# A change to a kernel

A Trainium2 kernel in raw Bass. Each change is traced through the code before it is run; then its result is given, and at the end why.

## The inputs

From the reference program:

~~~python
kernel_name = 'mk_dlrm_tower_d1_rec_r8_24e716'
~~~

The reference program's inputs, by name, type and shape:

~~~text
r_dense_features: float32 [512, 128]
ids: int32 [512, 26]
tbl_0: float32 [12500, 128]
tbl_1: float32 [1250, 128]
tbl_2: float32 [1250, 128]
tbl_3: float32 [1000, 128]
tbl_4: float32 [12500, 128]
tbl_5: float32 [125000, 128]
tbl_6: float32 [1250, 128]
tbl_7: float32 [12500, 128]
tbl_8: float32 [1250, 128]
tbl_9: float32 [1000, 128]
tbl_10: float32 [1000, 128]
tbl_11: float32 [1250, 128]
tbl_12: float32 [12500, 128]
tbl_13: float32 [12500, 128]
tbl_14: float32 [1250, 128]
tbl_15: float32 [1000, 128]
tbl_16: float32 [1000, 128]
tbl_17: float32 [1000, 128]
tbl_18: float32 [1250, 128]
tbl_19: float32 [12500, 128]
tbl_20: float32 [1250, 128]
tbl_21: float32 [1000, 128]
tbl_22: float32 [12500, 128]
tbl_23: float32 [12500, 128]
tbl_24: float32 [1000, 128]
tbl_25: float32 [1000, 128]
W_top1: float32 [607, 512]
b_top1: float32 [512]
W_top2: float32 [512, 256]
b_top2: float32 [256]
W_top3: float32 [256, 1]
~~~

## The kernel

This version passes the check below.

~~~python
from contextlib import ExitStack
import concourse.bass as bass
from concourse import mybir
F32 = mybir.dt.float32
F32R = mybir.dt.float32r
I32 = mybir.dt.int32
ALU = mybir.AluOpType
ACT = mybir.ActivationFunctionType
P = 128
SLOTS = 32
ONEHOT = [4, 10, 11, 16, 17, 18, 22, 25, 26]
GROUPS = [[(0, 4)], [(12, 4)], [(5, 4)], [(9, 1), (19, 3)], [(23, 2)]]
def features(group):
    return [f + k for f, n in group for k in range(n)]
ORDER = [
    "h h g0:0 h g1:0 h g2:0 h g3:0 h g4:0 h h h",
    "u0:0 g0:1 u1:0 g1-4:1 u0-1:1",
    "g0-1:2 x0 l0-1:0 g2:2 l2-3:0 g3:2 e0 g4:2 y0",
    "u0:2 x1 l0:1 u1:2 l1-3:1 g0:3 e1 g1:3 y1",
    "x2 l0-1:2 g2:3 l2-3:2 g3-4:3 u0:3 x3 u1:3 e2 l0-1:3 y2 l2-3:3 e3 y3",
]
def plan_steps():
    kinds = {"h": "hot", "g": "group", "u": "gram", "l": "l1", "e": "end", "y": "y", "x": "x"}
    steps, hots = [], 0
    for word in " ".join(ORDER).split():
        kind, what = word[0], word[1:]
        if kind == "h":
            steps.append(("hot", 0, hots))
            hots += 1
        elif kind in "xey":
            steps.append((kinds[kind], int(what)))
        else:
            what, _, tile = what.partition(":")
            first, _, last = what.partition("-")
            for n in range(int(first), int(last or first) + 1):
                steps.append((kinds[kind], int(tile), n))
    return steps
def dlrm_tower(nc, dense, ids, tables, w1, b1, w2, b2, w3, out):
    B, D = dense.shape
    NF = len(tables) + 1
    N1, N2 = w2.shape
    T = B // P
    NCOL = NF - 1
    NQ = (NCOL + 3) // 4
    GB = 4
    UG = 16
    GT = 2
    UB = GB * UG
    NU = P // UB
    GC = GT * NCOL
    BK = 512
    BG = UG // 2
    NG4 = P // GB
    assert BG * GC <= BK and B == BK
    NH = len(ONEHOT)
    R8 = 8
    RP = tables[ONEHOT[0] - 1].shape[0] // R8
    NG = len(GROUPS)
    NPAIR = NF * (NF - 1) // 2
    ND = 2
    ACT_CHUNKS = (3, 6)
    DVE_CHUNKS = tuple(c for c in range(R8) if c not in ACT_CHUNKS)
    OHB = 10
    RAW = 2
    SPLIT = 2
    gathered = [f for g in GROUPS for f in features(g) if f]
    assert D == P and N1 == BK and sorted(gathered + ONEHOT) == list(range(1, NF))
    assert all(tables[f - 1].shape[0] == R8 * RP for f in ONEHOT) and w1.shape[0] == 2 * D + NPAIR
    steps = plan_steps()
    banked = [s for s in steps if s[0] in ("hot", "group")]
    def bank_of(s):
        return banked.index(s) % 2
    def stored_by_act(s):
        return s[0] == "hot" or s[2] in ((1, 3, 4) if s[1] == 0 else (0, 2, 4))
    def stored_count(s):
        return sum(stored_by_act(b) == stored_by_act(s) for b in banked[:banked.index(s) + 1])
    def pair_row(i):
        return D + i * NF - i * (i + 1) // 2
    NB = N1 // P
    SPREAD = RP // 16 * 16
    KF = 4
    FOLDED_ONES = 3 * P // 4 + NF - 1 - 4 * KF
    ONES_AT = 32 * (NCOL % 4)
    def depth(k):
        return ONES_AT + 1 if k == NQ - 1 else P
    def folds():
        for r in range(4):
            at = P // 4 * r
            k, top = KF, 4 * KF + 1
            if r == 0:
                yield k, k + 1, at + top, NF - top, KF - 1, at
                yield k + 1, k + 2, at + top + 4, NF - top - 4, KF - 2, at
            else:
                yield k, k + 2, at + top, NF - top, KF - 2, at
            if 4 * (KF + 2) + r < NCOL:
                yield k + 2, k + 3, at + top + 8, NF - top - 8, KF - 3, at
    def fold_to(i):
        for k0, k1, src, _, to, at in folds():
            if k0 <= i // 4 < k1 and src // 32 == i % 4:
                return to + i // 4 - k0, at + 32 * (i % 4) + i + 1 - src
    assert all(m <= 4 * (to + k - k0) + at // 32 + 1 for k0, k1, _, m, to, at in folds() for k in range(k0, k1))
    PACKS = len(list(folds())) + 1
    def act_stores(q):
        return q >= 2
    with ExitStack() as ctx:
        def sb(name, shape, dt=F32):
            return ctx.enter_context(nc.sbuf_tensor(name, shape, dt))
        def sem(name):
            return ctx.enter_context(nc.semaphore(name))
        ids_i = sb("ids_i", [P, T, NF - 1], I32)
        ids_f = sb("ids_f", [P, T, NF - 1])
        ids_t = sb("ids_t", [NF - 1, B], F32R)
        x_rows = sb("x_rows", [P, T, D])
        rows = sb("rows", [P, T, len(gathered), D])
        emb_t = sb("emb_t", [P, T, P, SLOTS])
        x_t = sb("x_t", [P, T, P])
        z = sb("z", [P, 2, NQ, P])
        w_pair = sb("w_pair", [P, NQ, N1])
        w_fold = sb("w_fold", [P, KF, N1])
        w_x = sb("w_x", [P, N1])
        w_2 = sb("w_2", [P, N1 // P, N2])
        w_3 = sb("w_3", [P, N2 // P])
        b_2 = sb("b_2", [P, N2 // P])
        zeros = sb("zeros", [P, 1])
        ident = sb("ident", [P, P])
        ident_r = sb("ident_r", [NF - 1, NF - 1], F32R)
        row_i = sb("row_i", [P, R8], I32)
        row_no = sb("row_no", [P, R8])
        neg_row = sb("neg_row", [P, R8])
        tab = sb("tab", [P, RAW, R8, D])
        tab_hi = sb("tab_hi", [P, SPLIT, R8, D], F32R)
        tab_lo = sb("tab_lo", [P, SPLIT, R8, D], F32R)
        hot = sb("hot", [P, OHB, B], F32R)
        away = sb("away", [P, 2, B])
        h1_t = sb("h1_t", [P, 2, NB, P])
        w_xb = h1_t[:, 1].rearrange("p c b -> p (c b)")
        h2_t = sb("h2_t", [P, N2 // P, P])
        y = sb("y", [1, P, T])
        ps = ctx.enter_context(nc.psum_tensor("ps", [P, 8, BK], F32))
        ROT, GRAM, H = 0, 2, 6
        IDV, IDA = 6, 4
        ids_in = sem("ids_in")
        x_in = sem("x_in")
        tab_in = [sem(f"tab_in{n}") for n in range(NH)]
        w_pair_in = sem("w_pair_in")
        w_fold_in = sem("w_fold_in")
        folded = [sem(f"folded{t}") for t in range(ND)]
        w_x_in = sem("w_x_in")
        w_2_in = sem("w_2_in")
        small_in = sem("small_in")
        rows_in = [[sem(f"rows_in{t}_{g}") for g in range(NG)] for t in range(T)]
        y_out = sem("y_out")
        zeros_ready = sem("zeros_ready")
        w_pair_zeroed = sem("w_pair_zeroed")
        ident_zeroed = sem("ident_zeroed")
        ident_ready = sem("ident_ready")
        row_i_ready = sem("row_i_ready")
        row_no_ready = sem("row_no_ready")
        pads_ready = sem("pads_ready")
        ids_f_ready = sem("ids_f_ready")
        ids_t_ps = sem("ids_t_ps")
        ids_t_ready = sem("ids_t_ready")
        w_x_ready = sem("w_x_ready")
        ids_bc_dve = sem("ids_bc_dve")
        ids_bc_act = sem("ids_bc_act")
        hi_ready = sem("hi_ready")
        lo_ready = sem("lo_ready")
        hot_dve = sem("hot_dve")
        away_ready = sem("away_ready")
        hot_act = sem("hot_act")
        hot_used = sem("hot_used")
        group_ps = sem("group_ps")
        stored_dve = sem("stored_dve")
        stored_act = sem("stored_act")
        gram_ps = sem("gram_ps")
        z_dve = sem("z_dve")
        z_act = sem("z_act")
        l1_ps = sem("l1_ps")
        h1_ready = sem("h1_ready")
        l2_ps = sem("l2_ps")
        h2_act = sem("h2_act")
        h2_dve = sem("h2_dve")
        y_ps = sem("y_ps")
        y_ready = sem("y_ready")
        def wait_stored(eng, s):
            eng.wait_ge(stored_act if stored_by_act(s) else stored_dve, stored_count(s))
        def wait_z(eng, units):
            eng.wait_ge(z_act, units)
            eng.wait_ge(z_dve, units)
        def wait_z_free(eng, t):
            eng.wait_ge(l1_ps, (t - 1) * NB)
        def z_copies(t, u):
            bank = GRAM + 2 * (u % 2)
            for q in range(GB):
                for r in range(4):
                    nq = len(range(r, NCOL, 4))
                    own = q % GT * NCOL
                    src = ps[32 * q:32 * q + SLOTS, bank:bank + 2, 0:BG * GC].rearrange(
                        "p k (g c) -> p k c g", g=BG)[:, :, own + r:own + NCOL:4, :]
                    dst = z[32 * r:32 * r + SLOTS, t % 2, 0:nq, q * NG4 + u * UG:q * NG4 + (u + 1) * UG].rearrange(
                        "p n (k g) -> p k n g", k=2)
                    yield q, src, dst
        def h2_ps(m):
            return ps[:, H + m, BK - N2:BK - N2 + P]
        Y_PS = ps[:, H, BK - P:BK]
        def block_ps(t, c):
            return ps[:, (ROT if t == T - 1 else H) + c % 2, c // 2 * P:(c // 2 + 1) * P]
        def group_copies(s):
            _, t, g = s
            m = 0
            for f0, n in GROUPS[g]:
                src = ps[:, ROT + bank_of(s), m * P:(m + n) * P]
                if f0 == 0:
                    yield (x_t[:, t].rearrange("p (q g) -> p q g", q=GB), src[:, 0:P].rearrange("p (g q) -> p q g", q=GB))
                yield emb_t[:, t, :, f0:f0 + n], src.rearrange("p (f b) -> p b f", f=n)
                m += n
        block = ctx.enter_context(nc.Block())
        @block.sync
        def _(sp):
            sp.dma_start(ids_i[:], ids.rearrange("(p t) f -> p t f", p=P)).then_inc(ids_in, 16)
            def load_table(n):
                if n >= RAW:
                    sp.wait_ge(lo_ready, n - RAW + 1)
                lines = tables[ONEHOT[n] - 1].rearrange("(p c) d -> p c d", c=R8)
                for p0, p1 in ((0, SPREAD), (SPREAD, RP)):
                    sp.dma_start(tab[p0:p1, n % RAW], lines[p0:p1]).then_inc(tab_in[n], 16)
            def load_pairs(first, last):
                for i in range(first, last):
                    at = 32 * (i % 4)
                    sp.dma_start(w_pair[at + i + 1:at + NF, i // 4, :],
                                 w1[pair_row(i):pair_row(i) + NF - 1 - i, :]).then_inc(w_pair_in, 16)
            for n in range(3):
                load_table(n)
            sp.dma_start(w_x[:], w1[0:D, :]).then_inc(w_x_in, 16)
            sp.dma_start(w_xb, w1[D + NPAIR:, :]).then_inc(w_x_in, 16)
            load_table(3)
            sp.wait_ge(w_pair_zeroed, 1)
            load_pairs(0, 8)
            load_table(4)
            load_pairs(8, 16)
            load_table(5)
            load_pairs(16, NCOL)
            sp.dma_start(w_pair[ONES_AT:ONES_AT + 1, NQ - 1, :],
                         b1.rearrange("(a n) -> a n", a=1)).then_inc(w_pair_in, 16)
            load_table(6)
            sp.dma_start(w_2[:], w2.rearrange("(c p) n -> p c n", p=P)).then_inc(w_2_in, 16)
            with nc.allow_non_contiguous_dma(reason="two short columns"):
                sp.dma_start(b_2[:], b2.rearrange("(m p) -> p m", p=P)).then_inc(small_in, 16)
                sp.dma_start(w_3[:], w3.rearrange("(m p) a -> p (m a)", p=P)).then_inc(small_in, 16)
            load_table(7)
            sp.wait_ge(w_pair_in, 16 * (NCOL + 1))
            sp.dma_start(w_fold[:], w_pair[:, 0:KF, :]).then_inc(w_fold_in, 16)
            load_table(8)
            sp.wait_ge(w_fold_in, 16)
            for i in range(4 * KF, NCOL):
                k, at = fold_to(i)
                sp.dma_start(w_fold[at:at + NF - 1 - i, k, :],
                             w1[pair_row(i):pair_row(i) + NF - 1 - i, :]).then_inc(w_fold_in, 16)
            sp.dma_start(w_fold[FOLDED_ONES:FOLDED_ONES + 1, KF - 1, :],
                         b1.rearrange("(a n) -> a n", a=1)).then_inc(w_fold_in, 16)
            for t in range(ND):
                wait_z(sp, (t + 1) * NU)
                for k0, k1, src, m, to, at in folds():
                    sp.dma_start(z[at:at + m, t % 2, to:to + k1 - k0, :],
                                 z[src:src + m, t % 2, k0:k1, :]).then_inc(folded[t], 16)
                sp.dma_start(z[FOLDED_ONES:FOLDED_ONES + 1, t % 2, KF - 1, :],
                             z[ONES_AT:ONES_AT + 1, t % 2, NQ - 1, :]).then_inc(folded[t], 16)
            sp.wait_ge(y_ready, T)
            sp.dma_start(out.rearrange("b a -> a b"), y[:].rearrange("a p t -> a (p t)")).then_inc(y_out, 16)
            sp.wait_ge(y_out, 16)
        @block.gpsimd
        def _(pool):
            nc.gpsimd.memset(ident[:], 0.0).then_inc(ident_zeroed, 1)
            nc.gpsimd.iota(row_i[:], pattern=[[1, R8]], base=0, channel_multiplier=R8).then_inc(row_i_ready, 1)
            pool.wait_ge(ident_zeroed, 1)
            nc.gpsimd.affine_select(out=ident[:], in_=ident[:], compare_op=ALU.not_equal, fill=1.0, base=0,
                                    pattern=[[-1, P]], channel_multiplier=1).then_inc(ident_ready, 1)
            pool.wait_ge(ids_in, 16)
            for t in range(T):
                for g, group in enumerate(GROUPS):
                    fetched = [f for f in features(group) if f]
                    for n, f in enumerate(fetched):
                        if n == 0 and g:
                            pool.wait_ge(rows_in[t][g - 1], 16 * sum(a > 0 for a in features(GROUPS[g - 1])))
                        elif n == 0 and t:
                            pool.wait_ge(rows_in[t - 1][NG - 1], 16 * len(features(GROUPS[NG - 1])))
                        pool.indirect_dma_start(
                            out=rows[:, t, gathered.index(f), :], out_offset=None, in_=tables[f - 1],
                            in_offset=bass.IndirectOffsetOnAxis(ids_i[:, t, f - 1:f], 0),
                        ).then_inc(rows_in[t][g], 16)
        @block.scalar
        def _(act):
            act.dma_start(x_rows[:], dense.rearrange("(p t) d -> p t d", p=P)).then_inc(x_in, 16)
            act.wait_ge(zeros_ready, 1)
            nc.scalar.copy(w_pair[:].rearrange("p k n -> p (k n)"),
                           zeros[:].to_broadcast([P, NQ * N1])).then_inc(w_pair_zeroed, 1)
            def split_hi(n):
                act.wait_ge(tab_in[n], 32)
                if n >= SPLIT:
                    act.wait_ge(hot_used, (n - SPLIT + 1) * R8)
                nc.scalar.copy(tab_hi[0:RP, n % SPLIT], tab[0:RP, n % RAW]).then_inc(hi_ready, 1)
            def build_hots(n):
                act.wait_ge(ids_bc_act, n + 1)
                if n == 0:
                    act.wait_ge(row_no_ready, 1)
                for m, c in enumerate(ACT_CHUNKS):
                    a = n * len(ACT_CHUNKS) + m
                    if a >= 2:
                        act.wait_ge(hot_act, a - 1)
                    nc.scalar.activation(away[0:RP, a % 2], ps[0:RP, IDA + n % 2, :], ACT.Abs,
                                         bias=neg_row[0:RP, c:c + 1]).then_inc(away_ready, 1)
                for m, c in enumerate(ACT_CHUNKS):
                    a = n * len(ACT_CHUNKS) + m
                    k = n * R8 + c
                    act.wait_ge(away_ready, a + 1)
                    if k >= OHB:
                        act.wait_ge(hot_used, k - OHB + 1)
                    nc.scalar.activation(hot[0:RP, k % OHB], away[0:RP, a % 2], ACT.Relu, bias=1.0,
                                         scale=-1.0).then_inc(hot_act, 1)
            def store_hot(s):
                _, _, n = s
                act.wait_ge(hot_used, (n + 1) * R8)
                nc.scalar.copy(emb_t[:, :, :, ONEHOT[n]],
                               ps[:, ROT + bank_of(s), :].rearrange("p (t b) -> p t b", t=T)).then_inc(stored_act, 1)
            split_hi(0)
            build_hots(0)
            split_hi(1)
            for s in steps:
                if s[0] == "hot":
                    n = s[2]
                    if n + 1 < NH:
                        build_hots(n + 1)
                    store_hot(s)
                    if n + 2 < NH:
                        split_hi(n + 2)
                elif s[0] == "group" and stored_by_act(s):
                    act.wait_ge(group_ps, s[1] * NG + s[2] + 1)
                    copies = list(group_copies(s))
                    for dst, src in copies[:-1]:
                        nc.scalar.copy(dst, src)
                    nc.scalar.copy(*copies[-1]).then_inc(stored_act, 1)
                elif s[0] == "gram":
                    _, t, u = s
                    act.wait_ge(gram_ps, t * NU + u + 1)
                    if u == 0 and t >= 2:
                        wait_z_free(act, t)
                    for q, src, dst in z_copies(t, u):
                        if act_stores(q):
                            last = nc.scalar.copy(dst, src)
                    last.then_inc(z_act, 1)
                elif s[0] == "l1":
                    _, t, c = s
                    if c == 0 and t >= 2:
                        act.wait_ge(l2_ps, 2 * (t - 1))
                    act.wait_ge(l1_ps, t * NB + c + 1)
                    nc.scalar.activation(h1_t[:, t % 2, c], block_ps(t, c), ACT.Relu).then_inc(h1_ready, 1)
                elif s[0] == "end":
                    t = s[1]
                    if t == 0:
                        act.wait_ge(small_in, 32)
                    act.wait_ge(l2_ps, 2 * t + 1)
                    if t >= 1:
                        act.wait_ge(y_ps, t)
                    nc.scalar.activation(h2_t[:, 0], h2_ps(0), ACT.Relu, bias=b_2[:, 0:1]).then_inc(h2_act, 1)
                elif s[0] == "y":
                    t = s[1]
                    act.wait_ge(y_ps, t + 1)
                    nc.scalar.copy(y[:, :, t].rearrange("a (g q) -> a q g", q=GB),
                                   Y_PS[0:1].rearrange("a (q g) -> a q g", q=GB)).then_inc(y_ready, 1)
        @block.vector
        def _(dve):
            nc.vector.memset(zeros[:], 0.0).then_inc(zeros_ready, 1)
            nc.vector.memset(emb_t[:, 0:2, :, NF:], 0.0)
            dve.wait_ge(ids_in, 16)
            nc.vector.tensor_copy(ids_f[:], ids_i[:]).then_inc(ids_f_ready, 1)
            dve.wait_ge(ident_ready, 1)
            nc.vector.tensor_copy(ident_r[:], ident[0:NF - 1, 0:NF - 1])
            dve.wait_ge(row_i_ready, 1)
            nc.vector.tensor_scalar(neg_row[:], row_i[:], -1.0, None, ALU.mult)
            nc.vector.tensor_copy(row_no[:], row_i[:]).then_inc(row_no_ready, 1)
            dve.wait_ge(ids_t_ps, 1)
            nc.vector.tensor_copy(ids_t[:], ps[0:NF - 1, IDV + 1, :]).then_inc(ids_t_ready, 1)
            dve.wait_ge(row_no_ready, 1)
            def split_lo(n):
                dve.wait_ge(hi_ready, n + 1)
                nc.vector.tensor_tensor(tab_lo[0:RP, n % SPLIT], tab[0:RP, n % RAW], tab_hi[0:RP, n % SPLIT].bitcast(F32),
                                        ALU.subtract).then_inc(lo_ready, 1)
            def build_hots(n):
                dve.wait_ge(ids_bc_dve, n + 1)
                for m, c in enumerate(DVE_CHUNKS):
                    if m == 2:
                        split_lo(n)
                    k = n * R8 + c
                    if k >= OHB:
                        dve.wait_ge(hot_used, k - OHB + 1)
                    nc.vector.tensor_scalar(hot[0:RP, k % OHB], ps[0:RP, IDV + n % 2, :], row_no[0:RP, c:c + 1],
                                            None, ALU.is_equal).then_inc(hot_dve, 1)
            build_hots(0)
            for s in steps:
                if s[0] == "hot":
                    n = s[2]
                    if n + 1 < NH:
                        build_hots(n + 1)
                    else:
                        nc.vector.memset(emb_t[:, 2:, :, NF:], 0.0)
                        nc.vector.memset(z[ONES_AT:ONES_AT + 1, :, NQ - 1, :], 1.0).then_inc(pads_ready, 1)
                        dve.wait_ge(w_x_in, 32)
                        nc.vector.tensor_tensor(w_x[:], w_x[:], w_xb, ALU.add).then_inc(w_x_ready, 1)
                elif s[0] == "group" and not stored_by_act(s):
                    dve.wait_ge(group_ps, s[1] * NG + s[2] + 1)
                    copies = list(group_copies(s))
                    for dst, src in copies[:-1]:
                        nc.vector.tensor_copy(dst, src)
                    nc.vector.tensor_copy(*copies[-1]).then_inc(stored_dve, 1)
                elif s[0] == "gram":
                    _, t, u = s
                    dve.wait_ge(gram_ps, t * NU + u + 1)
                    if u == 0 and t >= 2:
                        wait_z_free(dve, t)
                    for q, src, dst in z_copies(t, u):
                        if not act_stores(q):
                            last = nc.vector.tensor_copy(dst, src)
                    last.then_inc(z_dve, 1)
                elif s[0] == "end":
                    t = s[1]
                    if t == 0:
                        dve.wait_ge(small_in, 32)
                    dve.wait_ge(l2_ps, 2 * t + 2)
                    if t >= 1:
                        dve.wait_ge(y_ps, t)
                    nc.vector.tensor_scalar(h2_t[:, 1], h2_ps(1), b_2[:, 1:2], 0.0, ALU.add, ALU.max).then_inc(h2_dve, 1)
        @block.tensor
        def _(pe):
            pe.wait_ge(ids_f_ready, 1)
            pe.wait_ge(ident_ready, 1)
            for t in range(T):
                last = nc.tensor.transpose(ps[0:NF - 1, IDV + 1, t * P:(t + 1) * P], ids_f[:, t], ident[:])
            last.then_inc(ids_t_ps, 1)
            def broadcast_ids(n):
                picks = ident_r[:, ONEHOT[n] - 1:ONEHOT[n]].to_broadcast([NF - 1, P])
                if n >= 2:
                    pe.wait_ge(hot_dve, (n - 1) * len(DVE_CHUNKS))
                nc.tensor.matmul(ps[:, IDV + n % 2, :], picks, ids_t[:], start=True, stop=True).then_inc(ids_bc_dve, 1)
                if n >= 2:
                    pe.wait_ge(hot_act, (n - 1) * len(ACT_CHUNKS))
                nc.tensor.matmul(ps[:, IDA + n % 2, :], picks, ids_t[:], start=True, stop=True).then_inc(ids_bc_act, 1)
            def wait_bank(s):
                k = banked.index(s)
                if k >= 2:
                    wait_stored(pe, banked[k - 2])
            def x_part(t, c):
                if t * NB + c >= 2:
                    pe.wait_ge(h1_ready, t * NB + c - 1)
                nc.tensor.matmul(block_ps(t, c), w_x[:, c * P:(c + 1) * P], x_t[:, t], start=True, stop=False)
            pe.wait_ge(ids_t_ready, 1)
            broadcast_ids(0)
            broadcast_ids(1)
            for s in steps:
                if s[0] == "hot":
                    n = s[2]
                    wait_bank(s)
                    pe.wait_ge(hi_ready, n + 1)
                    bank = ps[:, ROT + bank_of(s), :]
                    for c in range(R8):
                        if c in ACT_CHUNKS:
                            pe.wait_ge(hot_act, n * len(ACT_CHUNKS) + ACT_CHUNKS.index(c) + 1)
                        else:
                            pe.wait_ge(hot_dve, n * len(DVE_CHUNKS) + DVE_CHUNKS.index(c) + 1)
                        one_hot = hot[0:RP, (n * R8 + c) % OHB]
                        nc.tensor.matmul(bank, tab_hi[0:RP, n % SPLIT, c], one_hot, start=c == 0, stop=False)
                        if c == 0:
                            pe.wait_ge(lo_ready, n + 1)
                        nc.tensor.matmul(bank, tab_lo[0:RP, n % SPLIT, c], one_hot,
                                         start=False, stop=c == R8 - 1).then_inc(hot_used, 1)
                    if n + 2 < NH:
                        broadcast_ids(n + 2)
                elif s[0] == "group":
                    _, t, g = s
                    feats = features(GROUPS[g])
                    if 0 in feats:
                        pe.wait_ge(x_in, 16)
                    pe.wait_ge(rows_in[t][g], 16 * (len(feats) - (0 in feats)))
                    wait_bank(s)
                    for m, f in enumerate(feats):
                        src = rows[:, t, gathered.index(f), :] if f else x_rows[:, t]
                        last = nc.tensor.transpose(ps[:, ROT + bank_of(s), m * P:(m + 1) * P], src, ident[:])
                    last.then_inc(group_ps, 1)
                elif s[0] == "gram":
                    _, t, u = s
                    if u == 0:
                        if t == 0:
                            pe.wait_ge(pads_ready, 1)
                        for b in [("group", t, g) for g in range(NG)] + [("hot", 0, NH - 1)]:
                            wait_stored(pe, b)
                    k = t * NU + u
                    if k >= 2:
                        wait_z(pe, k - 1)
                    for g in range(UG):
                        bank, col = GRAM + 2 * (u % 2) + g // BG, g % BG * GC
                        for q in range(0, GB, GT):
                            b0 = u * UB + g * GB + q
                            last = nc.tensor.matmul(ps[32 * q:32 * (q + GT), bank, col:col + GC],
                                                    emb_t[:, t, b0:b0 + GT, :].rearrange("p b f -> p (b f)"),
                                                    emb_t[:, t, b0:b0 + GT, 0:NCOL], start=True, stop=True)
                    last.then_inc(gram_ps, 1)
                elif s[0] == "x":
                    t = s[1]
                    if t == 0:
                        pe.wait_ge(hot_dve, NH * len(DVE_CHUNKS))
                        pe.wait_ge(hot_act, NH * len(ACT_CHUNKS))
                        pe.wait_ge(w_x_ready, 1)
                        pe.wait_ge(w_fold_in, 16 * (NCOL - 4 * KF + 2))
                    if t == ND:
                        pe.wait_ge(w_pair_in, 16 * (NCOL + 1))
                    if 1 <= t < T - 1:
                        pe.wait_ge(y_ready, t)
                    x_part(t, 1)
                    x_part(t, 0)
                elif s[0] == "l1":
                    _, t, c = s
                    cols = slice(c * P, (c + 1) * P)
                    if c >= 2:
                        x_part(t, c)
                    elif c == 0 and t < ND:
                        pe.wait_ge(folded[t], 16 * PACKS)
                    elif c == 0:
                        wait_z(pe, (t + 1) * NU)
                    weights, nk = (w_fold, KF) if t < ND else (w_pair, NQ)
                    for k in range(nk):
                        last = nc.tensor.matmul(block_ps(t, c), weights[0:depth(k), k, cols], z[0:depth(k), t % 2, k, :],
                                                start=False, stop=k == nk - 1)
                    last.then_inc(l1_ps, 1)
                elif s[0] == "end":
                    t = s[1]
                    if t == 0:
                        pe.wait_ge(w_2_in, 16)
                    elif t == T - 1:
                        pe.wait_ge(y_ready, t)
                    for m in range(N2 // P):
                        for c in range(NB):
                            if m == 0:
                                pe.wait_ge(h1_ready, t * NB + max(c + 1, NB - 1))
                            last = nc.tensor.matmul(h2_ps(m), w_2[:, c, m * P:(m + 1) * P], h1_t[:, t % 2, c],
                                                    start=c == 0, stop=c == NB - 1)
                        last.then_inc(l2_ps, 1)
                elif s[0] == "y":
                    t = s[1]
                    if t == 0:
                        pe.wait_ge(small_in, 32)
                    pe.wait_ge(h2_act, t + 1)
                    nc.tensor.matmul(Y_PS, w_3[:, 0:1].to_broadcast([P, P]), h2_t[:, 0], start=True, stop=False)
                    pe.wait_ge(h2_dve, t + 1)
                    nc.tensor.matmul(Y_PS, w_3[:, 1:2].to_broadcast([P, P]), h2_t[:, 1], start=False, stop=True).then_inc(y_ps, 1)
def kernel(**inputs):
    import numpy as _np
    import concourse.bacc as _bacc
    from concourse import mybir as _mybir
    from concourse.bass_utils import run_bass_kernel_spmd as _run
    nc = _bacc.Bacc("TRN2", target_bir_lowering=False, num_devices=1)
    arrays, aps = {}, {}
    tables = [f"tbl_{n}" for n in range(26)]
    for name in ["r_dense_features", "ids", *tables, "W_top1", "b_top1", "W_top2", "b_top2", "W_top3"]:
        a = _np.ascontiguousarray(inputs[name])
        arrays[f"in_{name}_dram"] = a
        aps[name] = nc.dram_tensor(f"in_{name}_dram", a.shape, _mybir.dt.from_np(a.dtype), kind="ExternalInput").ap()
    out = nc.dram_tensor("out_dram", (inputs["r_dense_features"].shape[0], 1), F32, kind="ExternalOutput").ap()
    dlrm_tower(nc, aps["r_dense_features"], aps["ids"], [aps[n] for n in tables], aps["W_top1"], aps["b_top1"],
               aps["W_top2"], aps["b_top2"], aps["W_top3"], out)
    r = _run(nc, [arrays], core_ids=[0])
    return r.results[0]["out_dram"]
~~~

## The check

Each version is built for the chip and then run in the instruction-level simulator with its race detector on. The run must end, and the outputs must be finite and agree with the reference within bounds. A version can fail by a data race, a semaphore race, a deadlock, NaN or inf, wrong values, a read of memory that it has not written, or a refusal by the build. The simulator fills memory that was never written with NaN and refuses most reads of bytes that still belong to an earlier tile. The race detector takes semaphore waits and drains, with what follows from them, as order. Queue order serves between TensorE's matmuls and transposes, except in the row-tile case below; on another engine it does not order a compute instruction's write after an earlier compute instruction's read, whatever the distance. It also counts as data races, when nothing orders them, two engines on one PSUM bank and 32-partition quadrant, reads included; two matmuls from different row tiles of one tiling mode into one bank and quadrant; and two Pool instructions in which different Q7 cores both read or both write the same 16 partitions, the cores being counted from each operand's start partition. A wait on an engine's compute instruction covers its earlier compute instructions. Most reads of SBUF or PSUM bytes last written under another tensor's name are refused, padding included.

## Change 1, to the kernel above

~~~diff
--- before.py
+++ after.py
@@ -276,18 +276,17 @@
             nc.gpsimd.affine_select(out=ident[:], in_=ident[:], compare_op=ALU.not_equal, fill=1.0, base=0,
                                     pattern=[[-1, P]], channel_multiplier=1).then_inc(ident_ready, 1)
             pool.wait_ge(ids_in, 16)
+            fetched = []
             for t in range(T):
                 for g, group in enumerate(GROUPS):
-                    fetched = [f for f in features(group) if f]
-                    for n, f in enumerate(fetched):
-                        if n == 0 and g:
-                            pool.wait_ge(rows_in[t][g - 1], 16 * sum(a > 0 for a in features(GROUPS[g - 1])))
-                        elif n == 0 and t:
-                            pool.wait_ge(rows_in[t - 1][NG - 1], 16 * len(features(GROUPS[NG - 1])))
+                    for n, f in enumerate(k for k in features(group) if k):
+                        if len(fetched) >= 2:
+                            pool.wait_ge(*fetched[-2])
                         pool.indirect_dma_start(
                             out=rows[:, t, gathered.index(f), :], out_offset=None, in_=tables[f - 1],
                             in_offset=bass.IndirectOffsetOnAxis(ids_i[:, t, f - 1:f], 0),
                         ).then_inc(rows_in[t][g], 16)
+                        fetched.append((rows_in[t][g], 16 * (n + 1)))
         @block.scalar
         def _(act):
             act.dma_start(x_rows[:], dense.rearrange("(p t) d -> p t d", p=P)).then_inc(x_in, 16)
~~~

### Trace

1. The diff has one hunk, in the Pool program.
   - `fetched = []` moves outside both loops and becomes a running list over all tiles and groups.
   - The two `n == 0` waits, on the whole previous group, are removed.
   - A new `pool.wait_ge(*fetched[-2])` precedes every fetch from the third onward.
   - After each fetch, `(rows_in[t][g], 16 * (n + 1))` is appended.
   - The hunk touches the semaphores `rows_in[t][g]`, the destination `rows`, and the offsets `ids_i`. Shapes and indices of the DMA are the same.

2. Does the loop still fetch the same features? `enumerate(k for k in features(group) if k)` yields 1,2,3 for group 0 of tile 0 (feature 0 is dropped), then 12 to 15, 5 to 8, 9,19,20,21, and 23,24. That is 3+4+4+4+2 = 17 fetches per tile and 68 over T = 4 tiles. Each goes to its own `rows[:, t, gathered.index(f), :]`, so no two fetches write the same bytes and there is no reuse to protect.

3. Do the consumers still get complete counts? The tensor program waits `pe.wait_ge(rows_in[t][g], 16 * (len(feats) - (0 in feats)))`: 48 for group 0, 64 for groups 1 to 3, 32 for group 4. Increments per semaphore are 3, 4, 4, 4 and 2 times 16, so each wait asks for the full total. Those waits can be met only when every DMA of the group has landed. The reads of `rows` stay ordered, and the offsets are still guarded by `pool.wait_ge(ids_in, 16)`.

4. Can the new wait block for ever? The entry `fetched[-2]` is always an already issued DMA, and its value 16*(n+1) is no larger than the sum of increments issued so far on that semaphore. At the first trip with a wait, f = 3: the list is [(rows_in[0][0], 16), (rows_in[0][0], 32)] and the wait is for 16, with 32 issued. At the first fetch of group 1, f = 12, `fetched[-2]` is (rows_in[0][0], 32), with 48 issued. No later instruction of Pool is needed for either, so there is no deadlock.

5. Which increments can meet the wait at f = 3? On the queue at that point are the fetch of f = 1 and the fetch of f = 2, both with `.then_inc(rows_in[t][g], 16)` on rows_in[0][0]. No wait stands between their issues, because `len(fetched) >= 2` is false for both. The semaphore can receive 32 in all, and the wait asks for 16.
   Would queue order make the first 16 belong to f = 1? The Trainium skill's DMA page says otherwise: a DMA's 16 is up to 16 engines each posting +1 independently, and when two DMAs in flight share one semaphore, a wait for the earlier one's count can pass on the later one's early engine completions. So 16 may be any mixture of both fetches. This wait is met by different increments.

6. Does the same occur further on? Group 1, fetch f = 14 (n = 2): `fetched[-2]` is (rows_in[0][1], 16), while f = 13 is also in flight on rows_in[0][1], so the shape is identical. At f = 12 the wait for 32 on rows_in[0][0] has f = 3 possibly in flight, so 48 are coming and 32 can be made from any of the three. At f = 13 `fetched[-2]` is (rows_in[0][0], 48), the full total, and that one is unambiguous. Tile 3's last fetch, f = 24, waits for (rows_in[3][3], 64), also full. Partial waits thus recur in each of the 20 groups, starting at the third fetch.

7. How did the removed waits stand? They were on `16 * sum(a > 0 ...)` for the previous group and on 32 for the previous tile's last group, always the complete total of one semaphore. Partial totals appear only with this hunk. Elsewhere, `sp.wait_ge(w_fold_in, 16)` is a count smaller than its semaphore's final total, but it is reached before any other `w_fold_in` DMA is issued, so only one increment can meet it.

8. Is there a data consequence? The early pass merely lets another fetch issue to a separate slot, so values would be right. The effect is confined to the semaphore rule, and nothing suggests NaN or wrong numbers. Data races on `rows` are excluded by step 3.

9. Weighing: the bytes, bounds and liveness hold. The fault is the wait for 16 on rows_in[0][0] at the third fetch, with two unordered DMAs incrementing that semaphore, and it stands in the program on every schedule. The check treats a wait that different increments can meet as a semaphore race, so that is the expected first failure.

Verdict before the run: it fails with a semaphore race (chance of passing: 8 in 100).

### Result

The version failed with a semaphore race.

~~~text
SemaphoreRace: Pool (I-165) waits for semaphore $118 rows_in0_0 >= 16, which can be met by Pool (I-159) (incremented it to 16) and also by Pool (I-162) (incremented it to 32): on hardware the wait may pass after either.
~~~

## Trying a fix

Step 5 found it: I-159 and I-162, the fetches of f = 1 and f = 2, raise rows_in0_0 to 16 and 32, and I-165, the wait before f = 3, asks for 16. Alternate fetches need separate semaphores; this also cures step 6's repeats.

~~~diff
--- before.py
+++ after.py
@@ -149,5 +149,5 @@
         w_2_in = sem("w_2_in")
         small_in = sem("small_in")
-        rows_in = [[sem(f"rows_in{t}_{g}") for g in range(NG)] for t in range(T)]
+        rows_in = [[[sem(f"rows_in{t}_{g}_{w}") for w in range(2)] for g in range(NG)] for t in range(T)]
         y_out = sem("y_out")
         zeros_ready = sem("zeros_ready")
@@ -286,6 +286,6 @@
                             out=rows[:, t, gathered.index(f), :], out_offset=None, in_=tables[f - 1],
                             in_offset=bass.IndirectOffsetOnAxis(ids_i[:, t, f - 1:f], 0),
-                        ).then_inc(rows_in[t][g], 16)
-                        fetched.append((rows_in[t][g], 16 * (n + 1)))
+                        ).then_inc(rows_in[t][g][n % 2], 16)
+                        fetched.append((rows_in[t][g][n % 2], 16 * (n // 2 + 1)))
         @block.scalar
         def _(act):
@@ -479,5 +479,6 @@
                     if 0 in feats:
                         pe.wait_ge(x_in, 16)
-                    pe.wait_ge(rows_in[t][g], 16 * (len(feats) - (0 in feats)))
+                    for w in range(2):
+                        pe.wait_ge(rows_in[t][g][w], 16 * ((len(feats) - (0 in feats) + 1 - w) // 2))
                     wait_bank(s)
                     for m, f in enumerate(feats):
~~~

Within a group, fetch n shares a semaphore only with n - 2, whose completion Pool awaits before issuing n, so no partial count is ambiguous. Across groups the waits ask for full totals. The tensor waits become 32 and 16 for three fetches, 32 and 32 for four, 16 and 16 for two. Twenty more semaphores are the new risk; numbering at $118 leaves likely room below 256. A wrong split would deadlock, but these totals match the increments. Chance of passing: 92 in 100.

The patched version passed the check.

The run confirms that no ambiguous wait is left in the patched version, which was not run on a chip. The patch cures the fault: each later fetch on a semaphore is issued after Pool's wait for the earlier one. Two fetches may still be in flight, so the change is kept whole; it gives up twenty more semaphores and a second tensor wait per group. No other printed place needs mending.

## Why change 1 failed

By the Trainium skill's DMA page, engine completions of a later DMA can fill an earlier one's count while both are in flight on one semaphore. Before the change, draining each group to its full total protected these lines.

On a chip the wait could really pass early, but it only paces the issue. Each fetch has its own slot in `rows`, and the transposes waited for the full group total, so no data would be harmed (not run).

The trace in hindsight. Step 5 decided it. Step 8's claim that values stay right fits the code but was not run on the failing version.

Step 6's "Partial waits thus recur in each of the 20 groups, starting at the third fetch" is wrong for group 4 if it is read group by group: that group has only two fetches. The partial wait before its f = 23 is for 48 on group 3's semaphore. Group 4's partial wait on 16 comes only at the next tile's f = 1, when f = 23 is `fetched[-2]`. Tile 3 has no next tile, so Pool never waits on rows_in[3][4], and 19 of the 20 semaphores get a partial wait.

The first result settles that the checker objects to the first such wait. The later waits of the same kind stood behind it unreported, and the patch cures them too. The patched version passed, so the check found no other fault behind them.

To carry over. When a change makes any engine wait for one DMA's count on a semaphore that other DMAs also increment, check that every increment the wait does not count is ordered after the wait or after the increments it counts. Where one is not, wait for a total that counts it too, or give the DMAs that can be in flight together separate semaphores.
